# A change to a kernel

A Trainium2 kernel in raw Bass. Each change is traced through the code before it is run; then its result is given, and at the end why.

## The inputs

From the reference program:

~~~python
kernel_name = 'mk_decoder_postln_d1_seqx_r8_bbb4d6'
~~~

The reference program's inputs, by name, type and shape:

~~~text
x: float32 [16, 128, 128]
ctx_1024: float32 [16, 128, 128]
L0_attn_ln_gamma: float32 [128]
L0_attn_ln_beta: float32 [128]
L0_attn_w_qkv: float32 [128, 3072]
L0_attn_w_out: float32 [1024, 128]
L0_attn_b_out: float32 [128]
L0_ffn_gate_w: float32 [128, 8]
L0_ffn_gate_b: float32 [8]
L0_ffn_w1: float32 [8, 128, 512]
L0_ffn_b1: float32 [8, 512]
L0_ffn_w2: float32 [8, 512, 128]
L0_ffn_b2: float32 [8, 128]
L0_ffn_ln_g: float32 [128]
L0_ffn_ln_b: float32 [128]
~~~

## The kernel

This version passes the check below. Parts that the changes do not touch are left out, as marked.

~~~python
import math
from contextlib import ExitStack
import concourse.bass as bass
from concourse import mybir
F32 = mybir.dt.float32
F32R = mybir.dt.float32r
U32 = mybir.dt.uint32
I32 = mybir.dt.int32
ALU = mybir.AluOpType
ACT = mybir.ActivationFunctionType
AX = mybir.AxisListType
B, N, D = 16, 128, 128
H, HD = 16, 64
PAIRS = H // 2
QUADS = H // 4
E, F = 8, 512
# ... lines 17 to 24 left out
SLOTS = 128
GROUPS = [(0, 10), (10, B)]
# ... lines 27 to 29 left out
TOKENS = [N * (n1 - n0) for n0, n1 in GROUPS]
TILES = [(2 * T - E) // SLOTS + E for T in TOKENS]
FIRST = [0, TILES[0]]
ALL_TILES = sum(TILES)
STRIDE = [2048, 1024]
ROWS = [E * S for S in STRIDE]
TAKEN = ALL_TILES * SLOTS
# ... lines 37 to 42 left out
WIDE = 2
SETS = [(n, n + WIDE) for n in range(0, B, WIDE)]
FIRST_SETS = GROUPS[0][1] // WIDE
Z_RING = 3
PAD = 8
def head_of(t, j):
    return 4 * (t // 2) + j, t % 2
def made(count, most):
# ... lines 51 to 58 left out
def turns(iteration):
    for b in range(-3, B + 3):
        iteration(Turn(b))
def after(eng, sem, count):
    if count > 0:
        eng.wait_ge(sem, count)
def decoder_kernel(nc, x, ctx_kv, ln_gamma, ln_beta, w_qkv, w_out, b_out, gate_w, gate_b,
                   w1, b1, w2, b2, ffn_g, ffn_b, rope, masks, route, ctx_t, out):
    with ExitStack() as stack:
        def sb(name, shape, dt=F32):
            return stack.enter_context(nc.sbuf_tensor(name, shape, dt))
        def sem(name):
            return stack.enter_context(nc.semaphore(name))
        x_slots = [nc.dram_tensor(f"x_slots_{g}", (ROWS[g], W), F32, kind="Internal").ap() for g in range(2)]
        y_tokens = nc.dram_tensor("y_tokens", (TAKEN + 2 * B * N, D), F32, kind="Internal").ap()
        ps = stack.enter_context(nc.psum_tensor("ps", [128, 8, 512], F32))
        proj_ps = [ps[:, 0, :], ps[:, 1, :]]
        turn_ps = ps[:, 2, :]
        score_ps = [ps[:, 3, :], ps[:, 4, :]]
        probsT_ps = ps[:, 5, :]
        pv_ps = ps[:, 6, :]
        small_ps = ps[:, 7, 0:N]
        logits_ps = ps[:, 7, N:N + E]
        rank_ps = ps[:, 7, 256:320]
        count_ps = ps[:, 7, 384:384 + E]
# ... lines 84 to 90 stand in the diff
        ones = sb("ones", [128, 128])
        routes = sb("routes", [128, ROUTE_COLS])
        iota8 = routes[:, 0:E]
        first_row = [routes[:, E:2 * E], routes[:, 2 * E:3 * E]]
        fills = routes[0:1, 24:36]
        upto = routes[0:1, 36:100].rearrange("p (e o) -> p e o", e=E)
        tile_no = routes[0:1, 100:131]
        tile_row = routes[0:1, 131:162]
        token_row = routes[:, 162:162 + B]
        taken_row = routes[:, 162 + B:162 + B + ALL_TILES]
        ropes = sb("ropes", [128, 2, 2, HD])
        vec_rows = sb("vec_rows", [2 + E * FT, 128])
        vec_cols = sb("vec_cols", [128, 2 + E * FT])
        gamma, beta = vec_cols[:, 0:1], vec_cols[:, 1:2]
        bout_bc = sb("bout_bc", [128, D])
        gateb_bc = sb("gateb_bc", [128, E])
        ffng_bc = sb("ffng_bc", [128, D])
        ffnb_bc = sb("ffnb_bc", [128, D])
        gatew = sb("gatew", [128, E])
        b2_bc = sb("b2_bc", [128, E * D])
        half = sb("half", [128, 1])
        euler = sb("euler", [128, 1])
        hold = sb("hold", [128, 1])
        table = sb("table", [128, 1])
        zeros = sb("zeros", [128, max(FULL) * W])
# ... lines 116 to 122 left out
        ctxT_in = sb("ctxT_in", [128, 2, N])
        xc = sb("xc", [128, 2, D])
        xn_f = sb("xn_f", [128, 2, N])
        xn_hi = sb("xn_hi", [128, 2, N], F32R)
        xn_lo = sb("xn_lo", [128, 2, N], F32R)
# ... lines 128 to 130 left out
        qT = sb("qT", [128, 2, 2, PAIRS, N])
        kT = sb("kT", [128, 2, PAIRS, N])
        v_sb = sb("v_sb", [128, 2, H * HD])
        probs = sb("probs", [128, QUADS, 4, N])
# ... lines 135 to 137 left out
        probsT = sb("probsT", [128, 2, 4, N])
        diag = probs[:, 0:3, :, :].rearrange("p q (n j) t -> p (q n) j t", j=2)
        headsT = sb("headsT", [128, 2, PAIRS, N])
        y1 = sb("y1", [128, D])
        x1 = sb("x1", [128, 2, D])
        x1T = sb("x1T", [128, N])
        cdots = sb("cdots", [128, N])
        cprobs = sb("cprobs", [128, N])
        cprobsT = sb("cprobsT", [128, N])
# ... lines 147 to 149 left out
        x2T = sb("x2T", [128, 2, N])
# ... lines 151 to 168 left out
        tile_e = sb("tile_e", [1, 31])
        tile_s = sb("tile_s", [1, 31])
        tile_r = sb("tile_r", [1, 31])
        expert_of = [sb(f"expert_of_{g}", [1, TILES[g]], I32) for g in range(2)]
        row_of = [sb(f"row_of_{g}", [1, TILES[g]], I32) for g in range(2)]
        x_in = sb("x_in", [128, RING, W])
        w1_in = sb("w1_in", [128, W_RING, F])
        xT = sb("xT", [128, 3, SLOTS])
        g_sb = sb("g_sb", [128, 2, FT, SLOTS])
        y_out = sb("y_out", [128, Y_RING, D])
        y_to = sb("y_to", [128, Y_RING, 1], U32)
        y_pair = sb("y_pair", [128, B, 2, D])
        z, z1, z2 = (sb(name, [128, Z_RING, WIDE, D]) for name in ("z", "z1", "z2"))
        res = y_pair[:, :, 0, :]
        shift_3 = sb("shift_3", [128, Z_RING * WIDE])
        class Norm:
            def __init__(self, name, tiles=1):
                self.stats = sb(name + "_stats", [128, tiles, 6])
                self.mv = sb(name + "_mv", [128, tiles, 2])
                self.veps = sb(name + "_veps", [128, tiles])
                self.rstd = sb(name + "_rstd", [128, tiles])
                self.s_stats = sem(name + "_stats_made")
                self.s_mv = sem(name + "_moments_made")
                self.s_veps = sem(name + "_veps_made")
# ... lines 193 to 202 stand in the diff
                for t in range(k):
                    dve.bn_aggr(self.mv[:, at + t, :], self.stats[:, at + t, :]).then_inc(self.s_mv, 1)
                dve.wait_ge(self.s_mv, self.tiles_done)
                dve.tensor_scalar(self.veps[:, at:at + k], self.mv[:, at:at + k, 1], EPS, None,
                                  ALU.add).then_inc(self.s_veps, 1)
            def root(self, pool, n, k=1, at=0):
                pool.wait_ge(self.s_veps, n)
                pool.tensor_tensor(self.rstd[:, at:at + k], self.veps[:, at:at + k], half[:, :].to_broadcast([128, k]),
                                   ALU.pow).then_inc(self.s_rstd, 1)
            def deviation(self, act, n, k, at):
                act.wait_ge(self.s_veps, n)
                act.activation(self.veps[:, at:at + k], self.veps[:, at:at + k], ACT.Sqrt).then_inc(self.s_dev, 1)
            def invert(self, dve, n, k, at):
                dve.wait_ge(self.s_dev, n)
                dve.reciprocal(self.rstd[:, at:at + k], self.veps[:, at:at + k]).then_inc(self.s_rstd, 1)
        norm_x, norm_1, norm_2 = Norm("norm_x"), Norm("norm_1"), Norm("norm_2")
        norm_f, norm_3 = Norm("norm_f", Z_RING * WIDE), Norm("norm_3", Z_RING * WIDE)
        s_x = [sem("x_first_loaded"), sem("x_rest_loaded")]
        s_first = sem("ident_and_vectors_loaded")
        s_rope = sem("rope_tables_loaded")
        s_bout = sem("b_out_loaded")
        s_const = sem("other_consts_loaded")
        s_wqkv = [sem(f"wqkv_chunk_{c}_loaded") for c in range(6)]
        s_ctx = [sem("ctx_even_loaded"), sem("ctx_odd_loaded")]
# ... lines 227 to 268 left out
        s_rot = sem("rot_made")
        s_probs = sem("probs_normalised")
        s_biased = sem("x_biased")
        s_xn_lo = sem("xn_lo_made")
        s_logits = sem("logits_made")
        s_logits_sb = sem("logits_copied")
        s_top = sem("largest_found")
        s_where = sem("largest_experts_found")
        s_diff = sem("logit_difference_made")
        s_gexp = sem("gate_exp_made")
        s_gsteps = [sem(f"gating_{g}_steps_done") for g in range(2)]
        s_choice = sem("choice_steps_done")
        s_summed = sem("earlier_batches_summed")
        s_rank = sem("ranks_made")
        s_rsteps = sem("row_steps_done")
        s_rows = sem("rows_made")
        s_tsteps = [sem(f"tile_list_{g}_steps_done") for g in range(2)]
        s_tiles = sem("tile_list_made")
        s_scattered = [sem(f"x2_scattered_{c}") for c in range(len(ROUTED))]
        s_x_in = [sem(f"tile_x_loaded_{n}") for n in range(RING)]
        s_w1_in = [sem(f"tile_w1_loaded_{n}") for n in range(W_RING)]
        s_xt = sem("tile_x_transposed")
        s_xt_sb = sem("tile_xT_copied")
        s_h = sem("tile_hidden_made")
        s_gelu = sem("tile_gelu_made")
# ... lines 294 to 300 stand in the diff
        s_mixed_pe = sem("last_experts_mixed")
        s_shift_3 = sem("last_shift_made")
        s_res_act = sem("final_normalised_by_ScalarE")
        s_shifted = sem("residual_shifted")
        s_z = sem("ffn_scaled")
        s_y3 = sem("ffn_residual_added")
        s_res = sem("final_normalised")
        s_out = sem("out_stored")
        block = stack.enter_context(nc.Block())
        def bcast(v):
            return v.rearrange("(a n) -> a n", a=1).to_broadcast([128, v.shape[0]])
        def group_of(u):
            g = 0 if u < TILES[0] else 1
            return g, u - FIRST[g]
        @block.sync
        def _(sp):
            x_t = x.rearrange("b p d -> p b d")
            sp.dma_start(x_all[:, 0:2, 0:D], x_t[:, 0:2, :]).then_inc(s_x[0], 16)
            for c, col in enumerate(CHUNKS):
                sp.dma_start(wqkv_in[c], w_qkv[:, col:col + CHUNK]).then_inc(s_wqkv[c], 16)
                if c == 1:
                    sp.dma_start(ropes[:, :, :, :], rope).then_inc(s_rope, 16)
            sp.dma_start(bout_bc[:, :], bcast(b_out)).then_inc(s_bout, 16)
            sp.dma_start(x_all[:, 2:B, 0:D], x_t[:, 2:B, :]).then_inc(s_x[1], 16)
            others = [(wout[:, :, :], w_out.rearrange("(t p) d -> p t d", p=128)),
# ... lines 326 to 329 left out
            for dst, src in others:
                sp.dma_start(dst, src).then_inc(s_const, 16)
            def clear(g, lo, per):
                dst = x_slots[g][lo:lo + 128 * per].rearrange("(p r) d -> p (r d)", p=128)
                sp.dma_start(dst, zeros[:, 0:per * W]).then_inc(s_cleared[g], 16)
# ... lines 335 to 337 left out
            def load_ctx(n):
                after(sp, s_cross, n - 1)
                sp.dma_start(ctx_in[:, n % 2, :], ctx_kv[n]).then_inc(s_ctx[n % 2], 16)
                sp.dma_start(ctxT_in[:, n % 2, :], ctx_t[n]).then_inc(s_ctx[n % 2], 16)
            def iteration(t):
                b = t.b
                if b == -1:
                    sp.wait_ge(s_zeros, 1)
# ... lines 346 to 350 left out
                    clear_group(1, range(E))
                    clear(1, ROWS[1] - SLOTS, 1)
                if b == 2:
                    sp.wait_ge(s_wqkv_lo[0], len(VECTOR_LOWS))
                    sp.wait_ge(s_wqkv_lo[1], len(POOL_LOWS))
                    sp.dma_start(w2_sb[:, :].rearrange("p (k d) -> p k d", d=D),
                                 w2.rearrange("e (f p) d -> p (e f) d", p=128)).then_inc(s_w2, 16)
                if t.has(-1) and b < B:
                    load_ctx(b - 1)
            turns(iteration)
            def load(u):
                g, t = group_of(u)
                n = u % RING
                row = sp.value_load(row_of[g][0:1, t:t + 1]).with_bounds(min_val=0, max_val=ROWS[g] - SLOTS)
                e = sp.value_load(expert_of[g][0:1, t:t + 1]).with_bounds(min_val=0, max_val=E - 1)
                after(sp, s_xt, u - RING + 1)
                after(sp, s_y, u - RING + 1)
                sp.dma_start(x_in[:, n, :], x_slots[g][bass.ds(row, SLOTS), :]).then_inc(s_x_in[n], 16)
                after(sp, s_h, 2 * (u - W_RING) + 2)
                sp.dma_start(w1_in[:, u % W_RING, :], w1.rearrange("e d f -> (e d) f")[bass.ds(e * D, D), :]
                             ).then_inc(s_w1_in[u % W_RING], 16)
            def scattered(tiles):
                for n in range(Y_RING):
                    sp.wait_ge(s_y_out[n], 16 * len(range(n, tiles, Y_RING)))
            def pair(k):
# ... lines 376 to 381 stand in the diff
                    sp.wait_ge(s_res_act, k - FIRST_SETS + 1)
                else:
                    sp.wait_ge(s_res, min(k, FIRST_SETS) + 1)
                sp.dma_start(out[n0:n1].rearrange("b p d -> p b d"), res[:, n0:n1, :]).then_inc(s_out, 16)
            sp.wait_ge(s_tiles, 1)
            for c in range(3):
                sp.wait_ge(s_scattered[c], SCATTERED[c])
            for u in range(LEAD):
                load(u)
            load_ctx(B - 1)
            for u in range(LEAD, ALL_TILES):
                if u == FIRST[1]:
                    sp.wait_ge(s_tiles, 2)
                    for c in (3, 4):
                        sp.wait_ge(s_scattered[c], SCATTERED[c])
                load(u)
                if u == PAIRS_AFTER:
                    scattered(TILES[0])
                if PAIRS_AFTER <= u < PAIRS_AFTER + FIRST_SETS:
                    pair(u - PAIRS_AFTER)
# ... lines 402 to 409 stand in the diff
        @block.scalar
        def _(act):
            for dst, src in [(ident[:, :], masks[0]), (vec_rows[0:1, :], ln_gamma.rearrange("(a n) -> a n", a=1)),
                             (vec_rows[1:2, :], ln_beta.rearrange("(a n) -> a n", a=1)),
                             (vec_rows[2:2 + E * FT, :], b1.rearrange("e (f p) -> (e f) p", p=128))]:
                act.dma_start(dst, src).then_inc(s_first, 16)
            def wqkv_high(c):
                act.wait_ge(s_wqkv[c], 16)
                act.activation(wqkv_hi[:, c, :], wqkv_in[c], ACT.Copy).then_inc(s_wqkv_hi, 1)
            wqkv_high(0)
            wqkv_high(1)
            act.wait_ge(s_vec, 1)
            def turned_copy(u):
                act.wait_ge(s_xt, u + 1)
                act.activation(xT[:, u % 3, :], xt_ps, ACT.Copy).then_inc(s_xt_sb, 1)
            def gelu(u, which, e):
                act.wait_ge(s_h, 2 * u + which + 1)
                for j in range(2):
                    f = 2 * which + j
                    ins = act.activation(g_sb[:, u % 2, f, :], h_ps[which][:, j * SLOTS:(j + 1) * SLOTS], ACT.Gelu,
                                         bias=vec_cols[:, bass.ds(e * FT + (2 + f), 1)])
                ins.then_inc(s_gelu, 1)
            def begin():
                turned_copy(0)
# ... lines 434 to 454 left out
            def exps(b, t):
                act.wait_ge(s_negmax, 4 * b + t + 1)
                after(act, s_probsT, 4 * (b - 1) + t + 1)
                for h in range(4):
                    e = act.activation(probs[:, t, h, :], score_ps[t % 2][:, h * N:(h + 1) * N], ACT.Exp,
# ... lines 460 to 479 left out
            def iteration(t):
# ... lines 481 to 496 left out
                if t.has(-2):
                    act.activation(x1T[:, :], turn_ps[:, 0:N], ACT.Copy).then_inc(s_x1T_sb, 1)
                if t.has(2):
                    after(act, s_proj, 6 * (b + 1))
                    for xn in (xn_f, xn_hi):
                        act.activation(xn[:, t.ring(2), :], turn_ps[:, 2 * N:3 * N], ACT.Identity, bias=beta,
# ... lines 503 to 519 left out
                if t.has(-3):
                    act.wait_ge(s_x2T, b - 2)
                    act.activation(x2T[:, t.ring(-3), :], turn_ps[:, 0:N], ACT.Copy).then_inc(s_x2T_sb, 1)
# ... lines 523 to 529 left out
                if t.has(-2):
                    act.wait_ge(s_cprobsT, b - 1)
                    act.activation(cprobsT[:, :], turn_ps[:, 0:N], ACT.Copy).then_inc(s_cprobsT_sb, 1)
# ... lines 533 to 540 left out
            def gate_first(k):
                n0, n1 = SETS[k]
                act.wait_ge(s_gsteps[0 if k < FIRST_SETS else 1], 3)
                act.wait_ge(s_paired[k], 16)
                after(act, s_z, k - Z_RING + 1)
                for n in range(n0, n1):
                    ins = act.activation(z[:, k % Z_RING, n - n0, :], y_pair[:, n, 0, :], ACT.Copy,
                                         scale=pair_g[:, 2, n:n + 1])
                ins.then_inc(s_gated, 1)
            def last_norm(k):
                n0, n1 = SETS[k]
                at = k % Z_RING * WIDE
                act.wait_ge(s_shift_3, k - FIRST_SETS + 1)
                for i in range(WIDE):
                    ins = act.activation(res[:, n0 + i, :], z2[:, k % Z_RING, i, :], ACT.Identity,
                                         bias=shift_3[:, at + i:at + i + 1], scale=norm_3.rstd[:, at + i:at + i + 1])
                ins.then_inc(s_res_act, 1)
            for u in range(EARLY_TILES, ALL_TILES):
                tile(u)
                if DIAGONALS_FROM <= u < DIAGONALS_FROM + B - GROUPS[1][0]:
                    n = GROUPS[1][0] + u - DIAGONALS_FROM
                    act.wait_ge(s_gsteps[1], 3)
                    act.wait_ge(s_probsT, 4 * B)
                    act.activation(diag[:, n - GROUPS[1][0], 0, :], ident[:, :], ACT.Copy,
                                   scale=pair_g[:, 2, n:n + 1]).then_inc(s_diag[0], 1)
# ... lines 566 to 571 stand in the diff
            for k in range(FIRST_SETS, len(SETS)):
                norm_3.deviation(act, k + 1, WIDE, k % Z_RING * WIDE)
                if FIRST_SETS < k:
                    last_norm(k - 1)
        @block.gpsimd
        def _(pool):
            pool.memset(qT[HD:128, :, 0, :, :], 0.0)
            pool.memset(qT[0:HD, :, 1, :, :], 0.0).then_inc(s_blank, 1)
            pool.wait_ge(s_blank, 1)
            pool.wait_ge(s_half, 1)
            def wqkv_low(c):
                pool.wait_ge(s_wqkv_hi, c + 1)
                pool.tensor_tensor(wqkv_lo[:, c, :], wqkv_in[c], wqkv_hi[:, c, :],
                                   ALU.subtract).then_inc(s_wqkv_lo[1], 1)
            def gate_exp(g):
                pool.wait_ge(s_diff, g + 1)
                n0, n1 = GROUPS[g]
                pool.tensor_tensor(pair_g[:, 1, n0:n1], euler[:, :].to_broadcast([128, n1 - n0]), pair_g[:, 0, n0:n1],
                                   ALU.pow).then_inc(s_gexp, 1)
            def scatter(c, n, j):
                g = GROUP_OF[c]
                pool.wait_ge(s_rows, c + 1)
                pool.wait_ge(s_cleared[g], CLEARED)
                pool.indirect_dma_start(out=x_slots[g], out_offset=bass.IndirectOffsetOnAxis(ap=rows[:, j, n:n + 1], axis=0),
                                        in_=x_all[:, n, :], in_offset=None).then_inc(s_scattered[c], 16)
# ... lines 597 to 604 left out
            def normalise(b, t):
                pool.wait_ge(s_rden, 4 * b + t + 1)
                pool.tensor_tensor(probs[:, t, :, :], probs[:, t, :, :],
                                   rden[:, t, :].unsqueeze(2).to_broadcast([128, 4, N]),
# ... lines 609 to 614 left out
            def send(u):
                n = u % Y_RING
                pool.wait_ge(s_y, u + 1)
                pool.indirect_dma_start(out=y_tokens, out_offset=bass.IndirectOffsetOnAxis(ap=y_to[:, n, :], axis=0),
# ... lines 619 to 629 left out
            def iteration(t):
# ... lines 631 to 633 left out
                if t.has(-3):
                    norm_2.root(pool, b - 2)
# ... lines 636 to 652 left out
                if t.has(3):
                    norm_x.root(pool, b + 4)
# ... lines 655 to 658 left out
                if t.has(-1):
                    norm_1.root(pool, b)
# ... lines 661 to 668 left out
                    pool.wait_ge(s_xc, b + 3)
                    pool.tensor_tensor(x_all[:, b + 2, 0:D], x_all[:, b + 2, 0:D], bout_bc[:, :], ALU.add).then_inc(s_biased, 1)
                drain(b, 3)
            turns(iteration)
            for u in range(EARLY_TILES, ALL_TILES):
                send(u)
                if LATE + 2 <= u < LATE + 2 + B - ROUTED[4][0]:
                    n = ROUTED[4][0] + u - LATE - 2
                    scatter(4, n, 0)
                    scatter(4, n, 1)
                if u == LATE + 6:
                    gate_exp(1)
                if DIAGONALS_FROM <= u < DIAGONALS_FROM + B - GROUPS[1][0]:
                    n = GROUPS[1][0] + u - DIAGONALS_FROM
                    pool.wait_ge(s_gsteps[1], 3)
                    pool.wait_ge(s_probsT, 4 * B)
                    pool.tensor_scalar(diag[:, n - GROUPS[1][0], 1, :], ident[:, :], pair_g[:, 3, n:n + 1], None,
                                       ALU.mult).then_inc(s_diag[1], 1)
                if u == SHIFT_AT:
                    shift(3)
                if u == SHIFT_AT + 2:
                    shift(4)
                for k in MIX_AT:
                    if u == MIX_AT[k] + 1:
# ... lines 693 to 698 stand in the diff
            dve.memset(half[:, :], -0.5).then_inc(s_half, 1)
            dve.memset(zeros[:, :], 0.0).then_inc(s_zeros, 1)
            dve.memset(ones[:, :], 1.0)
            for buf in sums:
                dve.memset(buf[:, 0:PAD, :], 0.0)
            def rope_products(b, c):
                dve.wait_ge(s_proj, 6 * b + c + 1)
                after(dve, s_rot, 4 * b + c - 1)
                p = proj_ps[c % 2].rearrange("p (h j) -> p h j", j=HD)
                for kind, dst in ((COS, rope_cos), (SIN, rope_sin)):
                    table = ropes[:, c % 2, kind, :].unsqueeze(1).to_broadcast([128, CHUNK // HD, HD])
                    ins = dve.tensor_tensor(dst[:, c % 2, :].rearrange("p (h j) -> p h j", j=HD), p, table, ALU.mult)
                ins.then_inc(s_roped, 1)
            def row_max(b, t):
                dve.wait_ge(s_scores, 4 * b + t + 1)
                dve.tensor_reduce(negmax[:, t, :], score_ps[t % 2].rearrange("p (h k) -> p h k", h=4), AX.X,
                                  ALU.max, negate=True).then_inc(s_negmax, 1)
            def recip(b, t):
                dve.wait_ge(s_exp, 4 * b + t + 1)
                dve.reciprocal(rden[:, t, :], den[:, t, :]).then_inc(s_rden, 1)
            def heads_copy(b, r, o):
                dve.wait_ge(s_pv, 2 * b + o + 1)
                dve.tensor_copy(headsT[:, r, 4 * o:4 * o + 4, :].rearrange("p a b -> p (a b)"),
                                pv_ps).then_inc(s_heads, 1)
            def normed(norm, n, dst, src):
                dve.wait_ge(norm.s_rstd, n)
                return dve.tensor_scalar(dst, src, norm.mv[:, 0, 0:1], norm.rstd[:, 0:1], ALU.subtract, ALU.mult)
# ... lines 726 to 741 left out
            def add_marks(c):
                n0, n1 = ROUTED[c]
                k = n1 - n0
                at, count, steps = SUMS[c]
# ... lines 746 to 748 left out
                if at > PAD:
                    dve.wait_ge(s_choice, CHOICE[c - 1] + 2 + SUMS[c - 1][2])
                    dve.tensor_copy(sums[0][:, PAD, :], carried[:, :])
                dve.tensor_tensor(sums[0][:, at:at + k, :], hot[:, 0, n0:n1, :], hot[:, 1, n0:n1, :],
                                  ALU.add).then_inc(s_choice, 1)
            def sum_step(c, step):
                at, count, steps = SUMS[c]
                src, dst = sums[step % 2], sums[(step + 1) % 2]
                lo, hi, back = PAD, PAD + count, 1 << step
                dve.wait_ge(s_choice, CHOICE[c] + 2 + step)
                ins = dve.tensor_tensor(dst[:, lo:hi, :], src[:, lo:hi, :], src[:, lo - back:hi - back, :], ALU.add)
                ins.then_inc(s_choice if step < steps - 1 else s_summed, 1)
            def carry_sum(c):
                at, count, steps = SUMS[c]
# ... lines 763 to 818 left out
            def gate_difference(g):
                n0, n1 = GROUPS[g]
                dve.wait_ge(s_top, n1)
                dve.tensor_tensor(pair_g[:, 0, n0:n1], top[:, n0:n1, 1], top[:, n0:n1, 0], ALU.subtract).then_inc(s_diff, 1)
            def gate_pair(g):
                n0, n1 = GROUPS[g]
# ... lines 825 to 874 left out
            def iteration(t):
# ... lines 876 to 880 left out
                if t.has(-3):
# ... lines 882 to 886 left out
                    norm_2.moments(dve, [y2[:, :]])
# ... lines 888 to 918 left out
                if t.has(3):
                    dve.wait_ge(s_x[0 if b + 3 < 2 else 1], 16)
                    norm_x.moments(dve, [x_all[:, b + 3, 0:D]])
# ... lines 922 to 925 left out
                if t.has(-1):
# ... lines 927 to 930 left out
                    norm_1.moments(dve, [y1[:, :]])
# ... lines 932 to 944 left out
                if t.has(-3):
                    logits_copy(b - 3)
                drain(b, 3)
                if b == -3:
                    dve.wait_ge(s_vecT, 1)
                    dve.tensor_copy(vec_cols[:, :], probsT_ps[:, 0:2 + E * FT]).then_inc(s_vec, 1)
                    wqkv_low(VECTOR_LOWS[0])
                if b == -2:
                    for c in VECTOR_LOWS[1:]:
                        wqkv_low(c)
                    dve.wait_ge(s_rope, 16)
                if b == 0:
                    dve.wait_ge(s_const, CONSTS)
            turns(iteration)
            def mix(k):
                n0, n1 = SETS[k]
                dve.wait_ge(s_gated, k + 1)
                for n in range(n0, n1):
                    cell = z[:, k % Z_RING, n - n0, :]
                    ins = dve.scalar_tensor_tensor(cell, y_pair[:, n, 1, :], pair_g[:, 3, n:n + 1], cell, ALU.mult, ALU.add)
                ins.then_inc(s_mixed, 1)
            def centre(k):
                at = k % Z_RING * WIDE
                if k < FIRST_SETS:
# ... lines 969 to 977 stand in the diff
                ins.then_inc(s_z, 1)
            def add_residual(k):
                n0, n1 = SETS[k]
                at = k % Z_RING * WIDE
                dve.wait_ge(norm_f.s_rstd, k + 1)
                dve.wait_ge(s_shifted, 3 if k < FIRST_SETS else len(ROUTED))
                dve.wait_ge(s_z, k + 1)
                for i in range(WIDE):
                    ins = dve.scalar_tensor_tensor(z2[:, k % Z_RING, i, :], z1[:, k % Z_RING, i, :],
                                                   norm_f.rstd[:, at + i:at + i + 1], x_all[:, n0 + i, 0:D], ALU.mult, ALU.add)
                ins.then_inc(s_y3, 1)
                dve.wait_ge(s_y3, k + 1)
                norm_3.moments(dve, [z2[:, k % Z_RING, i, :] for i in range(WIDE)], at)
            def last_norm(k):
                n0, n1 = SETS[k]
                at = k % Z_RING * WIDE
                dve.wait_ge(norm_3.s_rstd, k + 1)
                for i in range(WIDE):
                    ins = dve.tensor_scalar(res[:, n0 + i, :], z2[:, k % Z_RING, i, :], norm_3.mv[:, at + i, 0:1],
                                            norm_3.rstd[:, at + i:at + i + 1], ALU.subtract, ALU.mult)
                ins.then_inc(s_res, 1)
            for u in range(EARLY_TILES, ALL_TILES):
                tile(u)
                if u == LATE:
# ... lines 1002 to 1009 left out
                    take_ranks(4)
                    pick_rows(4)
                    make_rows(4)
                if u == LATE + 3:
                    count_tiles(1)
                if u == LATE + 4:
                    place_tiles(1)
                if u == LATE + 5:
                    list_tiles(1)
                    gate_difference(1)
                if u == LATE + 14:
                    gate_pair(1)
                for k in MIX_AT:
                    if u == MIX_AT[k] + 3:
                        last_norm(k)
                    if u == MIX_AT[k]:
                        mix(k)
                    if u == MIX_AT[k] + 1:
                        centre(k)
                    if u == MIX_AT[k] + 2:
                        add_residual(k)
            def invert(norm, k):
                norm.invert(dve, k - FIRST_SETS + 1, WIDE, k % Z_RING * WIDE)
            def shift_of(k):
                at = k % Z_RING * WIDE
# ... lines 1035 to 1040 stand in the diff
            for k in range(FIRST_SETS, len(SETS)):
                invert(norm_f, k)
                add_residual(k)
                if FIRST_SETS < k:
                    invert(norm_3, k - 1)
                    shift_of(k - 1)
            k = len(SETS) - 1
            invert(norm_3, k)
            last_norm(k)
        @block.tensor
        def _(pe):
            pe.wait_ge(s_first, 16 * 4)
            pe.transpose(probsT_ps[:, 0:2 + E * FT], vec_rows[:, :], ident[0:2 + E * FT, 0:2 + E * FT]).then_inc(s_vecT, 1)
            def project(b, r, c):
                if c == 0:
                    pe.wait_ge(s_xn_lo, b + 1)
                if c < 2:
                    after(pe, s_v, 2 * b + c - 1)
                else:
                    pe.wait_ge(s_roped, 4 * b + c - 1)
                if b == 0:
                    engine = 0 if c in VECTOR_LOWS else 1
                    pe.wait_ge(s_wqkv_lo[engine], (VECTOR_LOWS, POOL_LOWS)[engine].index(c) + 1)
                pe.matmul(proj_ps[c % 2], xn_hi[:, r, :], wqkv_hi[:, c, :], start=True, stop=False)
                pe.matmul(proj_ps[c % 2], xn_hi[:, r, :], wqkv_lo[:, c, :], start=False, stop=False)
                pe.matmul(proj_ps[c % 2], xn_lo[:, r, :], wqkv_hi[:, c, :], start=False,
                          stop=True).then_inc(s_proj, 1)
            def turned_copied(b):
                after(pe, s_x1T_sb, made(b - 1, B))
                after(pe, s_xn, made(2 * (b + 3), 2 * B))
            def transpose_rot(b, c):
# ... lines 1072 to 1079 left out
                for p in range(4):
                    ins = pe.transpose(turn_ps[:, p * N:(p + 1) * N], rot[:, c % 2, p * 128:(p + 1) * 128], ident[:, :])
                ins.then_inc(s_rotT, 1)
            def turn_three(t):
                b = t.b
                after(pe, s_rotT_sb, made(4 * b + 4, 4 * B))
                after(pe, s_cprobsT_sb, made(b - 2, B))
                turned_copied(b - 1)
                if t.has(-2):
                    pe.wait_ge(s_x1, b - 1)
                    ins = pe.transpose(turn_ps[:, 0:N], x1[:, t.ring(-2), :], ident[:, :])
                if t.has(2):
                    pe.wait_ge(s_xc, b + 3)
                    ins = pe.transpose(turn_ps[:, 2 * N:3 * N], xc[:, t.ring(2), :], ident[:, :])
                ins.then_inc(s_turned, 1)
            def scores(b, r, t):
# ... lines 1096 to 1099 left out
                for j in range(4):
                    pair, side = head_of(t, j)
                    ins = pe.matmul(score_ps[t % 2][:, j * N:(j + 1) * N], qT[:, r, side, pair, :], kT[:, r, pair, :],
                                    start=True, stop=True)
                ins.then_inc(s_scores, 1)
            def transpose_probs(b, t):
                pe.wait_ge(s_probs, 4 * b + t + 1)
                after(pe, s_probsT_sb, 4 * b + t)
                for j in range(4):
                    ins = pe.transpose(probsT_ps[:, j * N:(j + 1) * N], probs[:, t, j, :], ident[:, :])
                ins.then_inc(s_probsT, 1)
            def values(b, r, o):
# ... lines 1112 to 1114 left out
                for j in range(8):
                    quad = 2 * o + j % 2
                    pair, side = head_of(quad, j // 2)
                    h = 2 * pair + side
                    ins = pe.matmul(pv_ps[HD * side:HD * side + HD, (j // 2) * N:(j // 2 + 1) * N],
                                    v_sb[:, r, h * HD:(h + 1) * HD], probsT[:, quad % 2, j // 2, :],
                                    start=True, stop=True)
                ins.then_inc(s_pv, 1)
            def router(n, r):
                pe.wait_ge(s_x2T_sb, n + 1)
                pe.wait_ge(s_y1, made(n + 3, B))
                pe.wait_ge(s_cdots, made(n + 2, B))
# ... lines 1127 to 1129 left out
            def ranks(c):
                n0, n1 = ROUTED[c]
                k = n1 - n0
                at, count, steps = SUMS[c]
                summed = sums[steps % 2]
                pe.wait_ge(s_summed, c + 1)
                before = summed[:, at - 1:at - 1 + k, :].rearrange("p n e -> p (n e)")
# ... lines 1137 to 1139 left out
                ins = pe.matmul(rank_ps[:, 0:k * E], ones[:, :], before, start=False, stop=True)
                if COUNTED[c]:
                    ins = pe.matmul(count_ps, ones[:, :], summed[:, PAD + count - 1, :], start=True, stop=True)
                ins.then_inc(s_rank, 1)
# ... lines 1144 to 1148 left out
            def hidden(u, which):
# ... lines 1150 to 1154 left out
                for j in range(2):
                    f = 2 * which + j
                    ins = pe.matmul(h_ps[which][:, j * SLOTS:(j + 1) * SLOTS], w1_in[:, n, f * 128:(f + 1) * 128],
                                    xT[:, u % 3, :], start=True, stop=True)
                ins.then_inc(s_h, 1)
            def expert_out(u, which, e):
# ... lines 1161 to 1165 left out
                for j in range(2):
                    f = 2 * which + j
                    ins = pe.matmul(oe_ps[u % 2], g_sb[:, u % 2, f, :], w2_sb[:, bass.ds(e * F + f * D, D)],
                                    start=(f == 0), stop=(f == FT - 1))
                if which == 1:
                    ins.then_inc(s_oe, 1)
# ... lines 1172 to 1198 left out
            def iteration(t):
# ... lines 1200 to 1207 left out
                if t.has(-3):
                    pe.wait_ge(s_cprobsT_sb, b - 2)
                    after(pe, s_y1, made(b - 1, B))
# ... lines 1211 to 1244 left out
                if t.has(-1):
# ... lines 1246 to 1251 left out
                    for p in range(PAIRS):
                        ins = pe.matmul(small_ps, headsT[:, t.ring(-1), p, :], wout[:, p, :], start=(p == 0),
                                        stop=(p == PAIRS - 1))
                    ins.then_inc(s_attn, 1)
# ... lines 1256 to 1258 left out
                if t.has(-3):
                    pe.wait_ge(s_x2, b - 2)
                    after(pe, s_rotT_sb, made(4 * (b + 1) + 1, 4 * B))
                    turned_copied(b)
                    pe.transpose(turn_ps[:, 0:N], x_all[:, b - 3, 0:D], ident[:, :]).then_inc(s_x2T, 1)
                drain(b, 2)
                if t.has(0):
                    scores(b, t.ring(0), 3)
                    transpose_probs(b, 1)
                if t.has(1):
                    transpose_rot(b + 1, 1)
                    project(b + 1, t.ring(1), 4)
                    project(b + 1, t.ring(1), 5)
                if t.has(-2):
                    pe.wait_ge(s_cexp, b - 1)
                    after(pe, s_rotT_sb, made(4 * (b + 1) + 2, 4 * B))
                    after(pe, s_x2T_sb, b - 2)
                    pe.transpose(turn_ps[:, 0:N], cprobs[:, :], ident[:, :]).then_inc(s_cprobsT, 1)
                if t.has(-3):
                    router(b - 3, t.ring(-3))
                drain(b, 3)
            turns(iteration)
            for u in range(EARLY_TILES, ALL_TILES):
                tile(u)
                if u == LATE + 1:
                    ranks(4)
            pe.wait_ge(s_rsteps, 3 * 4 + 1)
# ... lines 1286 to 1297 stand in the diff
ROUTE_COLS = 162 + B + ALL_TILES
SUMS = [(PAD, 5, 3), (PAD + 1, 4, 2), (PAD + 1, 3, 2), (PAD, 3, 2), (PAD + 1, 4, 2)]
BEGIN = (B, 0)
EARLY = {(B, 1): [0], (B, 2): [1, 2], (B, 3): [3], (B + 1, 0): [4], (B + 1, 1): [5], (B + 1, 2): [6], (B + 1, 3): [7],
         (B + 2, 0): [8], (B + 2, 1): [9], (B + 2, 2): [10], (B + 2, 3): [11]}
EARLY_TILES = 12
LATE = 12
ACT_HEADS = 8
CHOSEN = [n1 + 3 for n0, n1 in ROUTED[0:4]]
RANKED = [first + 1 for first in CHOSEN]
SCATTER_AT = {(10, 0): [(0, 0, 0)], (10, 1): [(0, 0, 1)], (10, 2): [(0, 1, 0)], (10, 3): [(0, 1, 1)],
              (11, 0): [(0, 2, 0)], (11, 1): [(0, 2, 1)], (11, 2): [(0, 3, 0)], (11, 3): [(0, 3, 1)],
              (12, 0): [(0, 4, 0)], (12, 1): [(0, 4, 1)],
              (13, 0): [(1, 5, 0)], (13, 1): [(1, 5, 1)], (13, 2): [(1, 6, 0)], (13, 3): [(1, 6, 1)],
              (14, 0): [(1, 7, 0)], (14, 1): [(1, 7, 1)],
              (14, 3): [(2, 8, 0), (2, 8, 1)], (15, 0): [(2, 9, 0), (2, 9, 1)],
              (17, 3): [(3, 10, 0), (3, 10, 1)], (18, 0): [(3, 11, 0), (3, 11, 1)], (18, 1): [(3, 12, 0), (3, 12, 1)]}
COUNTED = [False, False, True, False, True]
# ... lines 1316 to 1322 stand in the diff
        'L0_ffn_ln_b']
def shape_constants():
    import numpy as np
    inv = (1.0 / 10000.0 ** (np.arange(0, HD, 2, dtype=np.float32) / np.float32(HD))).astype(np.float32)
    angle = np.arange(N, dtype=np.float32)[:, None] * inv[None, :]
    sin, cos = np.sin(angle), np.cos(angle)
    table = np.stack([np.concatenate([cos, cos], 1), np.concatenate([sin, -sin], 1)], 1)
    rope = np.stack([table * np.float32(HD ** -0.5), table], 1).astype(np.float32)
    masks = np.zeros((3, 128, 128), np.float32)
    masks[0] = np.eye(128)
    masks[1] = np.triu(np.ones((128, 128)), 1) * -1e10
    masks[2] = np.triu(np.ones((128, 128)), 1)
    experts = np.arange(E)
    line = np.concatenate([experts, experts * STRIDE[0], experts * STRIDE[1], np.arange(12) * SLOTS,
                           (experts[None, :] <= experts[:, None]).reshape(-1), np.arange(31), np.arange(31) * SLOTS])
    line = np.broadcast_to(line, (128, line.size))
    place = np.arange(128)[:, None]
    token_row = TAKEN + 2 * (N * np.arange(B)[None, :] + place)
    taken_row = SLOTS * np.arange(ALL_TILES)[None, :] + place
    route = np.concatenate([line, token_row, taken_row], 1).astype(np.float32)
    return {"rope": rope, "masks": masks, "route": route}
def kernel(**inputs):
    import numpy as _np
    import concourse.bacc as _bacc
    from concourse import mybir as _mybir
# ... lines 1348 to 1355 left out
    args.append(nc.dram_tensor("out_0_dram", (B, N, D), F32, kind="ExternalOutput").ap())
# ... lines 1357 to 1359 left out
~~~

## The check

Each version is built for the chip and then run in the instruction-level simulator with its race detector on. The run must end, and the outputs must be finite and agree with the reference within bounds. A version can fail by a data race, a semaphore race, a deadlock, NaN or inf, wrong values, a read of memory that it has not written, or a refusal by the build. The simulator fills memory that was never written with NaN and refuses most reads of bytes that still belong to an earlier tile. The race detector takes semaphore waits and drains, with what follows from them, as order. Queue order serves between TensorE's matmuls and transposes, except in the row-tile case below; on another engine it does not order a compute instruction's write after an earlier compute instruction's read, whatever the distance. It also counts as data races, when nothing orders them, two engines on one PSUM bank and 32-partition quadrant, reads included; two matmuls from different row tiles of one tiling mode into one bank and quadrant; and two Pool instructions in which different Q7 cores both read or both write the same 16 partitions, the cores being counted from each operand's start partition. A wait on an engine's compute instruction covers its earlier compute instructions. Most reads of SBUF or PSUM bytes last written under another tensor's name are refused, padding included.

## Change 1, to the kernel above

~~~diff
--- before.py
+++ after.py
@@ -84,7 +84,7 @@
         h_ps = [ps[:, 0, 0:256], ps[:, 1, 0:256]]
         oe_ps = [ps[:, 3, 0:D], ps[:, 5, 0:D]]
         xt_ps = ps[:, 4, 0:SLOTS]
-        mix_ps = [ps[:, 2, 0:WIDE * D], ps[:, 6, 0:WIDE * D], ps[:, 7, 0:WIDE * D]]
+        mix_ps = [ps[:, bank, 0:D] for bank in (2, 6, 7, 0, 1, 4)]
         ident = sb("ident", [128, 128])
         cmask = sb("cmask", [128, 128])
         earlier = sb("earlier", [128, 128])
@@ -193,10 +193,12 @@
                 self.s_rstd = sem(name + "_rstd_made")
                 self.s_dev = sem(name + "_deviation_made") if tiles > 1 else None
                 self.tiles_done = 0
-            def moments(self, dve, tiles, at=0):
+            def moments(self, dve, tiles, at=0, made=None):
                 k = len(tiles)
                 self.tiles_done += k
                 for t, tile in enumerate(tiles):
+                    if made is not None:
+                        dve.wait_ge(s_mixed_pe, made + t + 1)
                     dve.bn_stats(self.stats[:, at + t, :], tile).then_inc(self.s_stats, 1)
                 dve.wait_ge(self.s_stats, self.tiles_done)
                 dve.memset(hold[:, :], 0.0)
@@ -294,7 +296,8 @@
         s_oe = sem("tile_out_made")
         s_y = sem("tile_out_biased")
         s_y_out = [sem(f"tile_out_scattered_{n}") for n in range(Y_RING)]
-        s_paired = [sem(f"pairs_loaded_{k}") for k in range(len(SETS))]
+        s_paired = [sem(f"pairs_loaded_{k}") for k in range(FIRST_SETS)]
+        s_paired_late = [sem(f"late_pairs_loaded_{n}") for n in range(GROUPS[1][0], B)]
         s_gated = sem("first_expert_gated")
         s_mixed = sem("experts_mixed")
         s_diag = [sem("gates_0_on_diagonal"), sem("gates_1_on_diagonal")]
@@ -376,6 +379,9 @@
                 n0, n1 = SETS[k]
                 src = y_tokens[TAKEN + 2 * N * n0:TAKEN + 2 * N * n1].rearrange("(n p j) d -> p n (j d)", p=N, j=2)
                 sp.dma_start(y_pair[:, n0:n1, :, :].rearrange("p n j d -> p n (j d)"), src).then_inc(s_paired[k], 16)
+            def late_pair(n):
+                src = y_tokens[TAKEN + 2 * N * n:TAKEN + 2 * N * (n + 1)].rearrange("(p j) d -> p (j d)", p=N)
+                sp.dma_start(y_pair[:, n, :, :].rearrange("p j d -> p (j d)"), src).then_inc(s_paired_late[n - GROUPS[1][0]], 16)
             def store(k):
                 n0, n1 = SETS[k]
                 if FIRST_SETS <= k < len(SETS) - 1:
@@ -402,8 +408,8 @@
             for k in range(FIRST_SETS - 1):
                 store(k)
             scattered(ALL_TILES)
-            for k in range(FIRST_SETS, len(SETS)):
-                pair(k)
+            for n in range(GROUPS[1][0], B):
+                late_pair(n)
             for k in range(FIRST_SETS - 1, len(SETS)):
                 store(k)
             sp.wait_ge(s_out, 16 * len(SETS))
@@ -566,6 +572,7 @@
                 for k in MIX_AT:
                     if u == MIX_AT[k]:
                         gate_first(k)
+            gate_first(FIRST_SETS - 1)
             act.activation(table[:, :], euler[:, :], ACT.Sqrt)
             for k in range(FIRST_SETS, len(SETS)):
                 norm_f.deviation(act, k + 1, WIDE, k % Z_RING * WIDE)
@@ -693,6 +700,9 @@
                         norm_f.root(pool, k + 1, WIDE, k % Z_RING * WIDE)
                     if u == MIX_AT[k] + 2:
                         norm_3.root(pool, k + 1, WIDE, k % Z_RING * WIDE)
+            k = FIRST_SETS - 1
+            norm_f.root(pool, k + 1, WIDE, k % Z_RING * WIDE)
+            norm_3.root(pool, k + 1, WIDE, k % Z_RING * WIDE)
         @block.vector
         def _(dve):
             dve.memset(euler[:, :], math.exp(INV_TEMP))
@@ -969,9 +979,8 @@
                     dve.wait_ge(s_mixed, k + 1)
                     mixed = [z[:, k % Z_RING, i, :] for i in range(WIDE)]
                 else:
-                    dve.wait_ge(s_mixed_pe, k - FIRST_SETS + 1)
-                    mixed = [mix_ps[k - FIRST_SETS][:, i * D:(i + 1) * D] for i in range(WIDE)]
-                norm_f.moments(dve, mixed, at)
+                    mixed = [mix_ps[n - GROUPS[1][0]] for n in range(*SETS[k])]
+                norm_f.moments(dve, mixed, at, None if k < FIRST_SETS else SETS[k][0] - GROUPS[1][0])
                 for i in range(WIDE):
                     ins = dve.scalar_tensor_tensor(z1[:, k % Z_RING, i, :], mixed[i], norm_f.mv[:, at + i, 0:1],
                                                    ffng_bc[:, :], ALU.subtract, ALU.mult)
@@ -1035,6 +1044,9 @@
                 dve.wait_ge(norm_3.s_rstd, k + 1)
                 dve.scalar_tensor_tensor(shift_3[:, at:at + WIDE], norm_3.mv[:, at:at + WIDE, 0], -1.0,
                                          norm_3.rstd[:, at:at + WIDE], ALU.mult, ALU.mult).then_inc(s_shift_3, 1)
+            mix(FIRST_SETS - 1)
+            centre(FIRST_SETS - 1)
+            add_residual(FIRST_SETS - 1)
             last_norm(FIRST_SETS - 1)
             for k in range(FIRST_SETS, len(SETS)):
                 centre(k)
@@ -1286,12 +1298,12 @@
             pe.wait_ge(s_diag[0], B - GROUPS[1][0])
             pe.wait_ge(s_diag[1], B - GROUPS[1][0])
             for k in range(FIRST_SETS, len(SETS)):
-                pe.wait_ge(s_paired[k], 16)
                 for i, n in enumerate(range(*SETS[k])):
-                    place = mix_ps[k - FIRST_SETS][:, i * D:(i + 1) * D]
+                    pe.wait_ge(s_paired_late[n - GROUPS[1][0]], 16)
+                    place = mix_ps[n - GROUPS[1][0]]
                     pe.matmul(place, diag[:, n - GROUPS[1][0], 0, :], y_pair[:, n, 0, :], start=True, stop=False)
                     ins = pe.matmul(place, diag[:, n - GROUPS[1][0], 1, :], y_pair[:, n, 1, :], start=False, stop=True)
-                ins.then_inc(s_mixed_pe, 1)
+                    ins.then_inc(s_mixed_pe, 1)
 VECTOR_LOWS, POOL_LOWS = [0, 2, 3], [1, 4, 5]
 CONSTS = 16 * 9
 CLEARED = 16 * (E + 1)
@@ -1316,7 +1328,7 @@
 SHIFT_AT = 22
 CHOICE = [sum(1 + SUMS[q][2] + (not COUNTED[q]) for q in range(c)) for c in range(len(ROUTED))]
 PAIRS_AFTER = 33
-MIX_AT = {0: 31, 1: 34, 2: 37, 3: 40, 4: 43}
+MIX_AT = {0: 31, 1: 34, 2: 37, 3: 40}
 DIAGONALS_FROM = 27
 _INS = ['x', 'ctx_1024', 'L0_attn_ln_gamma', 'L0_attn_ln_beta', 'L0_attn_w_qkv', 'L0_attn_w_out', 'L0_attn_b_out',
         'L0_ffn_gate_w', 'L0_ffn_gate_b', 'L0_ffn_w1', 'L0_ffn_b1', 'L0_ffn_w2', 'L0_ffn_b2', 'L0_ffn_ln_g',
~~~

### Trace

**1. Hunks in order.**
- `mix_ps`: three 256-column regions in banks 2, 6, 7 become six 128-column regions in banks 2, 6, 7, 0, 1, 4.
- `moments`: new argument `made`, a wait on `s_mixed_pe` before each `bn_stats`.
- Semaphores: `s_paired` shrinks from 8 to 5, and `s_paired_late` adds 6.
- SP: `late_pair(n)` for n = 10..15 replaces `pair(5..7)`.
- ScalarE: `gate_first(4)` after the tile loop.
- Pool: `norm_f.root` and `norm_3.root` for k = 4 after its loop.
- DVE: `centre` takes per-batch PSUM. `mix(4)`, `centre(4)`, `add_residual(4)` stand before `last_norm(4)`.
- PE: one wait and one increment per batch.
- `MIX_AT` loses `4: 43`.

**2. Constants.** GROUPS (0,10),(10,16) give TOKENS 1280 and 768. TILES are 2552//128+8 = 27 and 1528//128+8 = 19, so ALL_TILES = 46. FIRST_SETS = 5, and sets 5, 6, 7 hold n = 10..15. The index n-10 runs 0..5, which fits the six entries of `mix_ps` and `s_paired_late`. In the old placing, k=4 had mix at 43, centre at 44, residual at 45, and its `last_norm` after the loop. All four now come after tile 45.

**3. Do the new banks 0, 1, 4 collide with tile work?** Tiles use `h_ps` in 0 and 1, and `xt_ps` in 4. ScalarE reads both, by `gelu` and `turned_copy`. The matmul for n=13 writes bank 0. It stands behind `pe.wait_ge(s_paired_late[3], 16)`. That DMA is issued after `scattered(ALL_TILES)`, which needs every `s_y_out`. Those need `send(45)`, which waits `s_y >= 46`, which follows the last expert output. That output reads `g_sb`, the result of the last gelu. The exact wait in `expert_out` is left out, but the data cannot be right without it. Tile 45's `turned_copy` feeds `hidden(45)`, so it is also behind this chain. A wait on a compute instruction covers earlier compute instructions of the same engine, so all ScalarE reads of banks 0, 1, 4 are ordered before the mixing matmuls.

**4. Banks 2, 6, 7.** n=10, 11, 12 use them. Bank 7's last tile-phase users are the ranks and counts; `pe.wait_ge(s_rsteps, 3 * 4 + 1)` still stands, and the same DMA chain puts tile-phase DVE work earlier. Banks 2 and 6 belong to attention, finished before it.

**5. PE writing against DVE reading among the mixes.** DVE reads bank 2 after `s_mixed_pe >= 1` while PE may write bank 6. Each batch has its own bank, and none is rewritten. The PSUM page's rule by bank × quadrant holds. Each group opens with `start=True` alone in its bank, so no other group's bits are cleared mid-accumulation.

**6. Counts of `s_mixed_pe`.** PE increments after each n: 1..6. `centre(5)` passes made=10-10=0 and waits for 1, 2; `centre(6)` passes 2 and waits for 3, 4; `centre(7)` passes 4 and waits for 5, 6. Only PE increments it. The later `scalar_tensor_tensor` reads of `mixed[i]` come after both waits. The parameter `made` hides the global function only inside `moments`, which does not call it. `s_mixed_pe` is a local of `decoder_kernel`, assigned before any call. Calls for k < 5 pass None.

**7. The late DMA.** Source rows are TAKEN+256n to TAKEN+256(n+1), rearranged to [128, 256]. Destination `y_pair[:, n, :, :]` as p (j d) is [128, 256]. `token_row` is TAKEN+2(N·n+place), the same layout. Every late semaphore gets one increment of 16 and one wait for 16. The last-phase writers of `res`, ScalarE for sets 5 and 6 and DVE for 7, follow `s_mixed_pe` waits on DVE, so PE's reads of `y_pair` are finished.

**8. Set 4: ring slot 1 of z.** `gate_first(4)` waits `s_paired[4] >= 16` (loaded at u=37) and `s_z >= 2`, so `centre(1)` has finished reading z slot 1. `mix(4)` waits `s_gated >= 5`; ScalarE has issued k=0..4 in order. Nothing is missing.

**9. z1, z2, stats on DVE for set 4.** Is `add_residual(4)`'s write of z2 slot 1 ordered after the read in `last_norm(1)` (u=37)? DVE queue order does not serve. `add_residual(2)` at u=39 waits `s_y3 >= 3` on an instruction issued later than that read, and covers it. z1 slot 1 was read by `add_residual(1)`, closed by `s_y3 >= 2`. `norm_3.mv` slot 1 has the same cover as z2.

**10. Pool roots.** `norm_f.root` waits `s_veps >= 5`, made by `centre(4)`. The DVE `add_residual(4)` waits `norm_f.s_rstd >= 5`, then makes `norm_3.s_veps` 5, which frees `norm_3.root`; `last_norm(4)` waits `norm_3.s_rstd >= 5`. No cycle. The rstd slots overwritten were last read by `add_residual(1)` and `last_norm(1)`, before those DVE increments.

**11. Two engines increment `s_rstd`.** Pool gives 1..5, DVE's `invert` gives 6..8. Could `invert(norm_f, 5)` come before Pool's fifth? DVE has itself passed `s_rstd >= 5` in `add_residual(4)`. For norm_3, `last_norm(4)` passes 5 first. The increments are ordered, so no semaphore race appears.

**12. Slot 1 again for set 7.** `centre(7)` writes z1, norm_f stats, mv and veps at slot 1. `add_residual(4)` waited `s_y3 >= 5` after reading z1, `s_z >= 5` after mv was read, and `s_rstd >= 5` after Pool read veps. `add_residual(7)` writes z2 slot 1, read by `last_norm(4)`; `s_y3 >= 6` in `add_residual(5)` covers that read. `norm_3.veps` was read by Pool before rstd 5.

**13. Deadlock across SP.** SP stores 0..3 first. `store(3)` waits `s_res >= 4`, made by `last_norm(3)` at u=43, without SP's later work. The late pairs follow, then `store(4)` waits `s_res >= 5`. DVE's `last_norm(4)` needs ScalarE and Pool, both of which reach set 4 after their last tile. `store(5)` and `store(6)` wait `s_res_act` 1 and 2; `store(7)` waits `s_res >= 6`, the sixth DVE norm. All are met.

**14. ScalarE's tail.** `gate_first(4)` precedes the Sqrt table activation and `norm_f.deviation(6)`, so it blocks nothing that DVE needs for `mix(4)`.

**15. Resources and operands.** Semaphores grow by three; the total cannot be formed from the printed lines. `bn_stats` reads fp32 PSUM on VectorE and the centring instruction has one PSUM tensor input, both legal.

**16. Weighing.** No fault was found. The riskiest new access is the mixing matmul into banks 0, 1 and 4, closed by `pe.wait_ge(s_paired_late[n - GROUPS[1][0]], 16)` behind `scattered(ALL_TILES)`. The residual risk is in the left-out tile lines and the semaphore total. The forecast is that the version passes.

Verdict before the run: it passes the check (chance of passing: 88 in 100).

### Result

The version passed the check.

## Why change 1 passed

A near version failed with a data race:

~~~text
PsumBankConflict: PSUM bank conflict (core 0): DVE READ(ps) and the earlier PE WRITE(ps) both use PSUM bank 2, partitions 0-31, and nothing orders them: the earlier instruction is PE instruction #1988 and engine DVE is only synchronized with PE instructions through #1986.
Prior Instruction I-11952 :  PE Matmult out=[dt.float32@ps_set+1152:[[4096, 128], [1, 128]]] in=[dt.float32@y_pair_set+2944:[[4096, 128], [1, 128]], dt.float32@probs_set+384:[[2048, 128], [1, 128]]] start_tensor_calc=False stop_tensor_calc=True tile_size=(128, 128) tile_position=(0, 0)  update:S[last_experts_mixed]++1
[cut]
~~~

From that version to this one:

~~~diff
--- before.py
+++ after.py
@@ -85,5 +85,5 @@
         oe_ps = [ps[:, 3, 0:D], ps[:, 5, 0:D]]
         xt_ps = ps[:, 4, 0:SLOTS]
-        mix_ps = [ps[:, 2, 0:WIDE * D], ps[:, 6, 0:WIDE * D], ps[:, 7, 0:WIDE * D]]
+        mix_ps = [ps[:, bank, 0:D] for bank in (2, 6, 7, 0, 1, 4)]
         ident = sb("ident", [128, 128])
         cmask = sb("cmask", [128, 128])
@@ -980,5 +980,5 @@
                     mixed = [z[:, k % Z_RING, i, :] for i in range(WIDE)]
                 else:
-                    mixed = [mix_ps[k - FIRST_SETS][:, i * D:(i + 1) * D] for i in range(WIDE)]
+                    mixed = [mix_ps[n - GROUPS[1][0]] for n in range(*SETS[k])]
                 norm_f.moments(dve, mixed, at, None if k < FIRST_SETS else SETS[k][0] - GROUPS[1][0])
                 for i in range(WIDE):
@@ -1301,5 +1301,5 @@
                 for i, n in enumerate(range(*SETS[k])):
                     pe.wait_ge(s_paired_late[n - GROUPS[1][0]], 16)
-                    place = mix_ps[k - FIRST_SETS][:, i * D:(i + 1) * D]
+                    place = mix_ps[n - GROUPS[1][0]]
                     pe.matmul(place, diag[:, n - GROUPS[1][0], 0, :], y_pair[:, n, 0, :], start=True, stop=False)
                     ins = pe.matmul(place, diag[:, n - GROUPS[1][0], 1, :], y_pair[:, n, 1, :], start=False, stop=True)
~~~

The easiest place to break is the finer wait. `dve.wait_ge(s_mixed_pe, made + t + 1)` lets DVE start on batch 10 after one increment, while PE may already be multiplying batch 11. What keeps this right is `mix_ps = [ps[:, bank, 0:D] for bank in (2, 6, 7, 0, 1, 4)]`, indexed by `mix_ps[n - GROUPS[1][0]]` on both engines: batch 10 is in bank 2, batch 11 in bank 6, and no late batch shares a bank with another.

The near version had `ps[:, 2, 0:WIDE * D]`, so batches 10 and 11 shared bank 2. Its message names the PE write at `ps_set+1152`, which is 2·512 + 128, the second half of `ps[:, 2, 0:WIDE * D]`. Its operands `y_pair_set+2944` (11·256 + 128) and `probs_set+384` are batch 11's second product. DVE was synchronized only through #1986, batch 10's last matmul, against #1988. The DVE read is likely batch 10's `bn_stats`; the printed message does not name its instruction. Disjoint columns do not help: the rule, in the check and in the PSUM page, is per bank and 32-partition quadrant.

The reused banks 0, 1 and 4 are released by `scattered(ALL_TILES)` before `late_pair(n)`, whose semaphore PE awaits.

On a chip. No chip run of this version is shown, and a pass in the simulator leaves that open.

The trace in hindsight. Step 5 decided it: one bank per late batch, none rewritten, so the early DVE read meets no PE write. Step 3 closed the other half, the reuse of banks 0, 1 and 4 after the tiles, though it rested on the left-out wait in `expert_out`. Step 6's counts 1 to 6 recount correctly, as do the set 4 ring and `s_rstd` orders in steps 8 to 12. Step 4 leaned on unprinted attention and rank code, and step 15 on a semaphore total that cannot be formed. The pass settles both for the build and the checker: no conflict in those banks was reported, and the build accepted the semaphores.

To carry over. When a wait on PE results is split from per pair to per item, check that the items no longer share a PSUM bank and quadrant, because disjoint columns of one bank still conflict. Where that takes further banks, find the wait that ends their earlier users.
